# Recurrent block, windowed attention stack and full attention over 2048 tokens

A Trainium2 kernel in raw Bass, and a series of changes to it. Each change is traced through the code, then its result is given.

The kernel appends a program to each engine for every phase, and semaphore counts order the engines. In the full-attention phase each of 16 heads runs 17 steps over 16 query tiles: scores go to PSUM banks 0 to 3, transposed probabilities to banks 4 and 5, the product with the values accumulates in bank 6, and the output projection uses bank 7. The scalar engine takes exponentials and writes the high parts of the split operands, the vector engine takes maxima and writes the low parts, and GPSIMD normalises queries and keys. A `Count` starts its semaphore above zero, so that `wait(eng, n)` asks for `n` real increments and small negative `n` pass at once. The last steps of a head also lay out the next head's queries and keys in banks 0 to 3.

## The inputs

The reference program's inputs, by name, type and shape:

~~~text
L0_attn_a_x: float32 [1, 2048, 128]
L0_attn_a_hawk_norm_gamma: float32 [128]
L0_attn_a_input_w: float32 [256, 128]
L0_attn_a_conv_w: float32 [128, 1, 4]
L0_attn_a_conv_b: float32 [128]
L0_attn_a_gates_w: float32 [256, 128]
L0_attn_a_gates_b: float32 [256]
L0_attn_a_forget_base: float32 [128]
L0_attn_a_output_w: float32 [128, 128]
L0_attn_a_gmlp_norm_gamma: float32 [128]
L0_attn_a_grow_w: float32 [512, 128]
L0_attn_a_shrink_w: float32 [128, 256]
L0_attn_b_ln_w: float32 [128]
L0_attn_b_ln_b: float32 [128]
L0_attn_b_Wq: float32 [128, 1024]
L0_attn_b_Wkv: float32 [128, 2048]
L0_attn_b_q_gamma: float32 [16, 1, 64]
L0_attn_b_k_gamma: float32 [16, 1, 64]
L0_attn_b_Wo: float32 [1024, 128]
L0_ffn_Wqkv: float32 [6, 128, 3072]
L0_ffn_q_scale: float32 [6, 64]
L0_ffn_k_scale: float32 [6, 64]
L0_ffn_Wo: float32 [6, 1024, 128]
L0_ffn_ln_g: float32 [6, 128]
L0_ffn_ln_b: float32 [6, 128]
L0_ffn_W1: float32 [6, 128, 682]
L0_ffn_b1: float32 [6, 682]
L0_ffn_W2: float32 [6, 341, 128]
L0_ffn_b2: float32 [6, 128]
~~~

## The kernel

This version passes the check below. Parts that the changes do not touch are left out, as marked.

~~~python
from contextlib import ExitStack
import numpy as np
import concourse.bass as bass
from concourse import mybir
ALU = mybir.AluOpType
ACT = mybir.ActivationFunctionType
AX = mybir.AxisListType
F32 = mybir.dt.float32
F32R = mybir.dt.float32r
BF16 = mybir.dt.bfloat16
P = 128
T = 2048
NT = T // P
H = 16
DH = 64
HP = H // 2
INNER = H * DH
WIN = 32
NW = P // WIN
DEPTH = 6
GT = 4
GW = GT * P
NG = T // GW
FF = 341
FCH = [(0, 128), (128, 128), (256, 85)]
NEG = -1e30
class Signal:
    def __init__(self, sem, per_group, early=0):
        self.sem, self.per_group, self.early = sem, per_group, early
    def start(self, eng, nth):
        n = self.per_group - (self.early if nth else 0)
        if n:
            eng.sem_inc(self.sem, n)
    def wait(self, eng, turn, n):
        count = turn * self.per_group + (self.per_group + n + 1)
        if not isinstance(count, int) or count > 0:
            eng.wait_ge(self.sem, count)
class Settle:
    def __init__(self, sem):
        self.sem = sem
    def __call__(self, eng):
        eng.sem_inc(self.sem, 1)
class Chain:
    def __init__(self, sem):
        self.sem, self.n = sem, 0
    def add(self, ins):
        self.n += 1
        ins.then_inc(self.sem, 1)
    def wait(self, eng):
        eng.wait_ge(self.sem, self.n)
def build_program(nc, d, out):
    ctx = ExitStack()
    with ctx:
        semaphores = {}
        def sem(name):
            if name not in semaphores:
                semaphores[name] = ctx.enter_context(nc.semaphore(name))
            return semaphores[name]
# ... lines 59 to 61 left out
        def keep(name, shape, dt=F32):
            return ctx.enter_context(nc.sbuf_tensor(name, shape, dt))
        ps = ctx.enter_context(nc.psum_tensor("ps", [P, 8, 512], F32))
# ... lines 65 to 73 left out
        def load_common(sp):
            sp.dma_start(xtok[:], d["x"].rearrange("(t p) c -> p t c", p=P)).then_inc(loads_done, 16)
            sp.dma_start(ident[:], d["ident"]).then_inc(loads_done, 16)
        engines["sync"].append(load_common)
        def set_half(pool):
            pool.memset(minus_half[:], -0.5).then_inc(half_set, 1)
        engines["gpsimd"].append(set_half)
        def add_phase(**programs):
            for name, program in programs.items():
                engines[name].append(program)
# ... lines 84 to 92 left out
        def store(sp):
            sp.wait_ge(x_ready[4], 1)
            sp.dma_start(out.rearrange("(t p) c -> p t c", p=P), xtok[:]).then_inc(out_stored, 16)
            sp.wait_ge(out_stored, 16)
# ... lines 97 to 99 left out
        def _(eng):
            for program in engines["sync"]:
                program(eng)
        @block.scalar
        def _(eng):
            for program in engines["scalar"]:
                program(eng)
        @block.vector
        def _(eng):
            for program in engines["vector"]:
                program(eng)
        @block.gpsimd
        def _(eng):
            for program in engines["gpsimd"]:
                program(eng)
        @block.tensor
        def _(eng):
            for program in engines["tensor"]:
                program(eng)
def per_token(ap, n=P):
    return ap.unsqueeze(2).broadcast_to([P, NT, n])
# ... lines 121 to 136 left out
def layernorm_gpsimd(pool, variance_ready, rstd_ready, small, minus_half, nth=1):
    pool.wait_ge(variance_ready, nth)
    pool.tensor_tensor(small[:, 2, 0:NT], small[:, 1, 0:NT], minus_half[:, 0:NT], ALU.pow) \
        .then_inc(rstd_ready, 1)
def transpose_tiles(pe, ps, src, ident, banks, ready):
    for b, bank in enumerate(banks):
        for k in range(4):
            last = pe.transpose(ps[:, bank, k * P:(k + 1) * P], src(4 * b + k), ident[:])
        last.then_inc(ready, 1)
def build_recurrent_block(nc, ps, xtok, ident, minus_half, small, d, sem, add_phase, loaded, half_set,
                          x_next):
    with ExitStack() as mem:
        def sb(name, shape, dt=F32):
            return mem.enter_context(nc.sbuf_tensor("a_" + name, shape, dt))
# ... lines 151 to 202 left out
    def vector(v):
# ... lines 204 to 206 left out
        v.wait_ge(w_loaded, 16 * n_w)
        v.tensor_scalar(cols[:, 0:2], cols[:, 0:2], float(np.sqrt(P)), None, ALU.mult).then_inc(cols_scaled, 1)
        v.memset(z[:, 0:3], 0.0).then_inc(zpad, 1)
        c = lambda i: tiny[:, i:i + 1]
# ... lines 211 to 230 left out
        chain.wait(v)
        v.tensor_scalar(c(11), c(10), -8.0, None, ALU.mult).then_inc(softplus_done, 1)
        v.wait_ge(z_sb, 4)
        chain.add(v.tensor_scalar(zc[:], z[:, 0:T], cw[:, 0:1], CB, ALU.mult, ALU.add))
# ... lines 235 to 278 left out
    def gpsimd(pool):
        pool.wait_ge(half_set, 1)
        layernorm_gpsimd(pool, var1, rstd1, small, minus_half)
        layernorm_gpsimd(pool, var2, rstd2, small, minus_half)
        layernorm_gpsimd(pool, var3, rstd3, small, minus_half)
    def tensor(pe):
# ... lines 285 to 299 left out
        for q in range(4):
            pe.matmul(ps[:, q, :], w_out[:], hid[:, 512 * q:512 * q + 512], start=True, stop=True) \
                .then_inc(y_ps, 1)
        pe.wait_ge(y_sb, 4)
        transpose_tiles(pe, ps, lambda t: yT[:, t * P:(t + 1) * P], ident, range(4, 8), tr[1])
        pe.wait_ge(norm_ready[1], 1)
# ... lines 306 to 323 left out
    def scalar(act):
        act.wait_ge(cols_scaled, 1)
        for b in range(4):
            act.wait_ge(tr[0], b + 1)
            act.activation(nT[:, 512 * b:512 * b + 512], ps[:, b, :], ACT.Copy, scale=G1).then_inc(nT_ready[0], 1)
        act.wait_ge(absx, 1)
        act.activation(tiny[:, 2:3], tiny[:, 1:2], ACT.Exp).then_inc(expx, 1)
        for q in range(4):
            act.wait_ge(u_ps, 4 + q + 1)
            act.activation(z[:, 3 + 512 * q:3 + 512 * q + 512], ps[:, 4 + q, :], ACT.Copy).then_inc(z_sb, 1)
        for q in range(4):
            act.activation(gate[:, 512 * q:512 * q + 512], ps[:, q, :], ACT.Gelu).then_inc(gate_sb, 1)
        for m, dst, bias in ((0, forget, BF), (1, insig, BI)):
            for q in range(4):
                act.wait_ge(fg_ps, 4 * m + q + 1)
                act.activation(dst[:, 512 * q:512 * q + 512], ps[:, 4 * m + q, :], ACT.Sigmoid, bias=bias) \
                    .then_inc(sig_sb, 1)
        act.wait_ge(sig_sb, 8)
        act.wait_ge(softplus_done, 1)
        act.activation(forget[:], forget[:], ACT.Exp, scale=tiny[:, 11:12]).then_inc(alpha_sb, 1)
        act.wait_ge(one_minus, 1)
        act.activation(beta[:], beta[:], ACT.Sqrt, bias=eps6[:]).then_inc(beta_sb, 1)
        for q in range(4):
            act.wait_ge(y_ps, q + 1)
            act.activation(yT[:, 512 * q:512 * q + 512], ps[:, q, :], ACT.Copy).then_inc(y_sb, 1)
        for b in range(4):
            act.wait_ge(tr[2], b + 1)
            act.activation(nT[:, 512 * b:512 * b + 512], ps[:, b, :], ACT.Copy, scale=G2).then_inc(nT_ready[1], 1)
        for q in range(4):
            for c in range(2):
                act.wait_ge(m_ps, 2 * q + c + 1)
                if q:
                    act.wait_ge(m_u, 2 * (q - 1) + c + 1)
                act.activation(beta[:, 512 * c:512 * c + 512], ps[:, 2 * c, :], ACT.Gelu).then_inc(m_gelu, 1)
            act.wait_ge(m_out, q + 1)
            act.activation(yT[:, 512 * q:512 * q + 512], ps[:, 4 + q, :], ACT.Copy).then_inc(m_sb, 1)
    eps6 = small[:, 7, 0:1]
    eps_set = sem("a_eps_set")
    def gpsimd_eps(pool):
        pool.memset(small[:, 7, 0:1], 1e-6).then_inc(eps_set, 1)
    def scalar_all(act):
        act.wait_ge(eps_set, 1)
        scalar(act)
    add_phase(gpsimd=gpsimd_eps)
    add_phase(sync=sync, vector=vector, gpsimd=gpsimd, tensor=tensor, scalar=scalar_all)
WIDE_SLOTS = 3
NARROW_BANK = 6
def psum_orders():
    def halves(what, j, ahead=0):
        return [(what, 2 * j, ahead), (what, 2 * j + 1, ahead)]
    wide, narrow = [], []
# ... lines 375 to 387 left out
def at(index):
    return slice(index, index + 1) if isinstance(index, int) else bass.ds(index, 1)
def build_window_stack(nc, nth, chain, settle, ps, xtok, ident, identb, minus_half, small, d, sem, add_phase,
# ... lines 391 to 393 left out
    with ExitStack() as mem:
        def sb(name, shape, dt=F32):
            return mem.enter_context(nc.sbuf_tensor(f"f{nth}_" + name, shape, dt))
# ... lines 397 to 435 left out
    def signal(name, per_group, early=0):
        return Signal(sem(f"f_{name}"), per_group, early)
# ... lines 438 to 475 left out
    V_DMAS = 10
    V_TURN = 16 * V_DMAS * GT // 2
# ... lines 478 to 495 left out
    def wide_slot(use):
        i = wide_uses.index(use)
        b = 2 * (i % WIDE_SLOTS)
        return ps[:, b:b + 2, :].rearrange("p b n -> p (b n)")
    def narrow_bank(use):
        return ps[:, NARROW_BANK + narrow_uses.index(use) % 2, :]
    def wait_room(pe, turn, use):
        order, uses, step = (wide, wide_uses, WIDE_SLOTS) if use in wide_uses else (narrow, narrow_uses, 2)
        i = uses.index(use)
        what, j, ahead = order[i - step]
        released[what](pe, turn + (ahead - order[i][2] - (1 if i < step else 0)), j)
# ... lines 507 to 568 left out
    def v_keys_wait(eng, turn, j):
        eng.wait_ge(v_keys[j % 2], turn * V_TURN + (16 * V_DMAS * (j // 2 + 1) + 1))
# ... lines 571 to 580 left out
        def room():
            shifted.wait(pe, base, scored - 1)
            prod_sb.wait(pe, base, 2 * (done // 3) + min(done % 3, 2) - 1)
            v_sb.wait(pe, base, done // 3 - 1)
            qkT_sb.wait(pe, base, transposed - 1)
# ... lines 586 to 625 left out
    def transpose_qk(pe, turn, j, u):
        normed.wait(pe, turn, 2 * j + u)
        for half in range(2):
# ... lines 629 to 634 left out
            last.then_inc(qkT_ps.sem, 1)
    def scores(pe, turn, j, first_mask=None):
        wait_room(pe, turn, ("s", j))
        dst = wide_slot(("s", j))
# ... lines 639 to 652 left out
    def transpose_probabilities(pe, turn, j):
        exp_sb.wait(pe, turn, j)
        for half in range(2):
            use = ("pT", 2 * j + half)
            wait_room(pe, turn, use)
            for c in range(4):
                hp = 4 * half + c
                src = pr[j % 2][:, 2 * hp:2 * hp + 2, :].rearrange("p a b -> p (a b)")
                last = pe.transpose(narrow_bank(use)[:, c * P:(c + 1) * P], src, ident[:])
            last.then_inc(pT_ps.sem, 1)
    def attend(pe, turn, j):
        wait_room(pe, turn, ("ctx", j))
# ... lines 665 to 675 left out
    def transpose_context(pe, turn, j):
        ctx_sb.wait(pe, turn, j)
        for half in range(2):
# ... lines 679 to 683 left out
            last.then_inc(cT_ps.sem, 1)
    def project_out(pe, turn, j):
        wait_room(pe, turn, ("o", j))
        for hp in range(HP):
            if hp % 4 == 0:
                cT_sb.wait(pe, turn, 2 * j + hp // 4)
            last = pe.matmul(narrow_bank(("o", j))[:, 0:P], wo[:, hp, :], cT[:, hp, :],
                             start=(hp == 0), stop=(hp == HP - 1))
        last.then_inc(o_ps.sem, 1)
    def tensor_turn(pe, turn, layer, g):
# ... lines 694 to 697 left out
        for j in range(1, GT):
# ... lines 699 to 712 left out
            scores(pe, turn, j)
            project_out(pe, turn, j - 1)
        transpose_qk(pe, turn + 1, 0, 0)
        project(pe, turn + 1, 1, "q")
# ... lines 717 to 720 left out
        transpose_context(pe, turn, GT - 1)
        project_out(pe, turn, GT - 1)
        project(pe, turn + 1, 1, "v")
        xf_sb.wait(pe, turn, 0)
# ... lines 725 to 752 left out
    def scalar(act):
        for s in (xs_sb, xf_sb, xs_moved, xf_moved, squared, v_sb, qkT_sb, exp_sb, pT_sb, cT_sb, xnT_sb, gelu_sb):
            s.start(act, nth)
        for b in range(4):
            act.wait_ge(t0, 4 * nth + b + 1)
            act.activation(hT[:, 512 * b:512 * b + 512], ps[:, b, :], ACT.Copy).then_inc(h0, 1)
        act.wait_ge(zeroed, nth + 1)
        act.wait_ge(consts, 16 * N_CONSTS * (nth + 1))
        begin, square_of, store_v, store_q, store_k, _, _, exponentials, _ = scalar_steps(act)
        begin(base, 0)
        square_of(base, 0, 0)
        square_of(base, 0, 1)
        store_v(base, 0)
        store_q(base, 0)
        square_of(base, 1, 0)
        store_k(base, 0)
        square_of(base, 1, 1)
        store_v(base, 1)
        exponentials(base, 0)
        store_q(base, 1)
        square_of(base, 2, 0)
        with act.Fori(0, DEPTH) as layer:
            with act.Fori(0, NG) as g:
                scalar_turn(act, base + layer * NG + g, layer, g)
    def scalar_steps(act):
        def shift(turn, group, dst, moved, ready):
            if isinstance(group, int):
                factor, cols = carried[DH:P, group:group + 1], slice(group * GW, (group + 1) * GW)
            else:
                factor, cols = carried[DH:P, bass.ds(group, 1)], bass.ds(group * GW, GW)
            act.activation(dst[DH:P, 0:1], dst[DH:P, GW:GW + 1], ACT.Copy, scale=factor).then_inc(moved.sem, 1)
# ... lines 784 to 787 left out
        def square_of(turn, j, u):
            proj.wait(act, turn, 3 * j + u)
            sums.wait(act, turn, 2 * j + u - 2)
            act.activation(sq[u][:].rearrange("p a b -> p (a b)"), wide_slot(("qk"[u], j)), ACT.Square) \
                .then_inc(squared.sem, 1)
# ... lines 793 to 814 left out
        def exponentials(turn, j):
            shifted.wait(act, turn, j)
            act.activation(pr[j % 2][:], pr[j % 2][:], ACT.Exp).then_inc(exp_sb.sem, 1)
        def store_probabilities(turn, j):
            ctx_ps.wait(act, turn, j - 1)
            for half in range(2):
                pT_ps.wait(act, turn, 2 * j + half)
                act.activation(pT[:, 4 * half:4 * half + 4, :].rearrange("p a b -> p (a b)"),
                               narrow_bank(("pT", 2 * j + half)), ACT.Copy).then_inc(pT_sb.sem, 1)
# ... lines 824 to 829 left out
        def begin(turn, group):
            proj.wait(act, turn, -1)
            x2.wait(act, turn, -2)
            settle(act)
            shift(turn, group, xs, xs_moved, xs_sb)
# ... lines 835 to 841 left out
    def scalar_turn(act, turn, layer, g):
# ... lines 843 to 869 left out
        settle(act)
        act.activation(xnT[:], narrow_bank(("xn", 0)), ACT.Identity, scale=vec(0), bias=vec(1)) \
            .then_inc(xnT_sb.sem, 1)
        exponentials(turn + 1, 0)
        for c, (o, m) in enumerate(FCH):
            ff_ps.wait(act, turn, c)
            u_sb.wait(act, turn, (-1, -2, 0)[c])
            settle(act)
            act.activation(gl[0:m, c % 2, :], wide_slot(("ff", c))[0:m, 0:GW], ACT.Gelu, bias=vec(6 + c, m)) \
                .then_inc(gelu_sb.sem, 1)
        store_q(turn + 1, 1)
# ... lines 881 to 889 left out
    def vector(v):
        for s in (prod_sb, sums, normed, maxed, shifted, summed, inverted, ctx_sb, x1, bn_done, mv_done,
                  xn_sb, u_sb, x2):
            s.start(v, nth)
        v.wait_ge(x_ready, 1)
        layernorm_vector(v, chain, var0, rstd0, xtok[:], lnx, lnsq, small, nth=nth + 1)
        v.sem_inc(n0, 1)
        v.wait_ge(t0, 4 * nth + 4)
        chain.add(v.memset(carried[:], 1.0))
        chain.wait(v)
        v.memset(carried[:, 0:1], 0.0)
        v.memset(xs[:], 0.0)
        v.memset(xf[:], 0.0)
        v.memset(gains[:, DEPTH], 1.0)
        v.wait_ge(consts, 16 * N_CONSTS * (nth + 1))
        v.tensor_copy(identb[:], ident[:])
        for i in range(2):
            v.tensor_copy(masks[:, i, :].rearrange("p (a c) -> p a c", c=2 * WIN),
                          mask32[:, i:i + 1, :].broadcast_to([P, 8, 2 * WIN]))
        for buf in (vtok[0], vtok[1], vbd[0], vbd[1], kT[0], kT[1]):
            last = v.memset(buf[:], 0.0)
        last.then_inc(zeroed, 1)
        v.wait_ge(h0, 4 * nth + 4)
        v.wait_ge(consts, 16 * N_CONSTS * (nth + 1))
        vector_first_tiles(v)
        with v.Fori(0, DEPTH) as layer:
            with v.Fori(0, NG) as g:
                vector_turn(v, base + layer * NG + g, layer, g)
        exp_sb.wait(v, end, 0)
        k_prev.wait(v, end, 1)
        rotated.wait(v, end, 4)
        rinv.wait(v, end, 4)
        qkT_sb.wait(v, end, 5)
        for a in range(2):
            v_keys_wait(v, end, a)
        for b in range(4):
            v.wait_ge(back_ps, 4 * nth + b + 1)
            x4 = xtok[:, 4 * b:4 * b + 4, :].rearrange("p a c -> p (a c)")
            chain.add(v.tensor_tensor(x4, x4, ps[:, b, :], ALU.add))
        chain.wait(v)
        v.sem_inc(x_next, 1)
    def vector_steps(v):
# ... lines 932 to 940 left out
        def norms(turn, j, u):
            rinv.wait(v, turn, 2 * j + u - 4)
            v.tensor_reduce(stat[:, j % 2, u, :], sq[u][:], axis=AX.X, op=ALU.add).then_inc(sums.sem, 1)
# ... lines 944 to 949 left out
        def softmax(turn, j):
            src = wide_slot(("s", j)).rearrange("p (h c) -> p h c", c=2 * WIN)
            s_ps.wait(v, turn, j)
            v.tensor_reduce(mx[:], src, axis=AX.X, op=ALU.max).then_inc(maxed.sem, 1)
            maxed.wait(v, turn, j)
            pT_ps.wait(v, turn, 2 * j - 3)
            v.tensor_tensor(pr[j % 2][:], src, mx[:].unsqueeze(2).broadcast_to([P, H, 2 * WIN]),
                            ALU.subtract).then_inc(shifted.sem, 1)
        def sum_up(turn, j):
            exp_sb.wait(v, turn, j)
            v.tensor_reduce(rs[j % 2][:], pr[j % 2][:], axis=AX.X, op=ALU.add).then_inc(summed.sem, 1)
            summed.wait(v, turn, j)
            v.reciprocal(rs[j % 2][:], rs[j % 2][:]).then_inc(inverted.sem, 1)
        def divide(turn, j):
            ctx_ps.wait(v, turn, j)
            cT_ps.wait(v, turn, 2 * j - 1)
            inverted.wait(v, turn, j)
            v.tensor_tensor(cn[:].rearrange("p (h c) -> p h c", c=DH),
                            wide_slot(("ctx", j)).rearrange("p (h c) -> p h c", c=DH),
                            rs[j % 2][:].unsqueeze(2).broadcast_to([P, H, DH]), ALU.mult) \
                .then_inc(ctx_sb.sem, 1)
        return products, norms, normalise, softmax, sum_up, divide
# ... lines 972 to 1070 left out
    def rotate(pool, turn, j, u):
# ... lines 1072 to 1080 left out
        settle(pool)
        pool.tensor_scalar(st, st, 1e-24, None, ALU.max).then_inc(clamped.sem, 1)
        clamped.wait(pool, turn, 2 * j + u)
        pool.tensor_tensor(st, st, minus_half[:, 0:H], ALU.pow).then_inc(rinv.sem, 1)
    def previous_keys(pool, turn, j):
# ... lines 1086 to 1088 left out
        pool.tensor_scalar(kT[j % 2][:, :, :, 0:WIN], kT[1 - j % 2][:, :, :, P:P + WIN], decay[:, 0:1],
                           None, ALU.mult).then_inc(k_prev.sem, 1)
    def gpsimd_turn(pool, turn, layer, g):
        following, following_layer = (g + 1) % NG, layer + ((g + 1) // NG)
# ... lines 1093 to 1106 left out
        settle(pool)
        pool.tensor_scalar(rstd[:], mv[:, :, 1], 1e-5, None, ALU.add).then_inc(rstd_a.sem, 1)
        rstd_a.wait(pool, turn, 0)
        pool.tensor_tensor(rstd[:], rstd[:], minus_half[:, 0:GT], ALU.pow).then_inc(rstd_sb.sem, 1)
# ... lines 1111 to 1114 left out
    N_CONSTS = 3 + 2 + 3 + 6
    add_phase(sync=sync, tensor=tensor, scalar=scalar, vector=vector, gpsimd=gpsimd)
def build_full_attention(nc, settle, ps, xtok, ident, minus_half, small, d, sem, add_phase, x_ready, x_next):
    NKB = T // 512
    QG = 2
    NGR = NT // QG
    KB = NT // NKB
    PT_BANK, C_BANK, O_BANK = 4, 6, 7
    with ExitStack() as mem:
        def sb(name, shape, dt=F32):
            return mem.enter_context(nc.sbuf_tensor("b_" + name, shape, dt))
# ... lines 1126 to 1136 left out
        lnv = sb("lnv", [P, 2])
        pr = [sb(f"pr{i}", [P, T]) for i in range(2)]
        v2 = sb("v2", [P, NT, 2, 2, DH], F32R)
        p_hi = [sb(f"p_hi{i}", [P, NT, QG, P], F32R) for i in range(2)]
        p_lo = [sb(f"p_lo{i}", [P, NT, QG, P], F32R) for i in range(2)]
        mx = sb("mx", [P, 2, NKB])
        nm = sb("nm", [P, 2])
        rs = sb("rs", [P, 4, QG, NKB])
        ri = sb("ri", [P, 2, 2, QG])
        cT = sb("cT", [P, 2, QG * P])
        y = sb("y", [P, NT, P])
        ssq = sb("ssq", [P, 4 * NT])
# ... lines 1149 to 1157 left out
    N_CONSTS = 8
    class Count:
        def __init__(self, name, ahead=0):
            self.sem, self.ahead = sem("b_" + name), ahead + 1
        def start(self, eng):
            eng.sem_inc(self.sem, self.ahead)
        def wait(self, eng, n):
            eng.wait_ge(self.sem, self.ahead + n)
    qkv_ps, dup_ps = Count("qkv_ps"), Count("dup_ps")
    s_ps, pT_ps, pv_kt, o_ps = Count("s_ps"), Count("pT_ps", 2 * NKB), Count("pv", 2 * NKB), Count("o_ps", 2)
    qkv_sb, v_hi, hi_sb = Count("qkv_sb"), Count("v_hi"), Count("hi_sb")
    exp_sb, p_hi_sb, c_sb = Count("exp", 2 * NKB), Count("p_hi"), Count("c_sb", 1)
    ss_sb, v_lo, lo_sb, sq_sums = Count("ss"), Count("v_lo"), Count("lo_sb"), Count("sq_sums")
    bank_max, neg_max, p_lo_sb = Count("bank_max"), Count("neg_max"), Count("p_lo", 2)
    rsum, rrec, y_sb = Count("rsum"), Count("rrec"), Count("y", QG)
    squared, rinv_sb, qk_sb = Count("squared"), Count("rinv"), Count("qk")
    def sync(sp):
# ... lines 1175 to 1184 left out
        for pair in range(HP + 1):
# ... lines 1186 to 1188 left out
            for u in range(3):
                src = d["b_Wq"][:, hp * P:(hp + 1) * P] if u == 0 else \
                    d["b_Wkv"][:, (u - 1) * INNER + hp * P:(u - 1) * INNER + (hp + 1) * P]
                sp.dma_start(w[pair % 2][:, u, :], src).then_inc(w_ld[pair % 2], 16)
    def unit(head, i):
        return head * NT + i
    def values_steps(i):
        if i == NT:
            return [(NGR - 2, (2, 3)), (NGR - 1, (0, 1, 2, 3))]
        if i < 3:
            return []
        g = (i - 3) // 2
        return [(g, (0, 1) if i % 2 else (2, 3))] if g < NGR - 1 else []
    def result_group(i):
        return (i - 5) // 2 if i >= 5 and i % 2 else None
    def projected(i):
        return (2 * i - 2, 2 * i - 1) if 1 <= i <= NT // 2 else ()
    def tensor(pe):
        for s in (qkv_ps, dup_ps, s_ps, pT_ps, pv_kt, o_ps):
            s.start(pe)
        pe.wait_ge(normed, 1)
# ... lines 1210 to 1213 left out
        for t in range(NT):
            project_tile(pe, 0, 0, t, 4)
        for u in range(2):
            for b in range(NKB):
# ... lines 1218 to 1220 left out
        with pe.Fori(0, HP // 2) as hq:
            for e in range(2):
                pair = 2 * hq + e
                for h2 in range(2):
                    tensor_head(pe, pair, 2 * pair + h2, h2, e, hq)
    def project_tile(pe, pair, parity, t, ring):
        bank = 8 - ring + t % ring
        qkv_sb.wait(pe, pair * NT + max(t - ring + 1, 0))
        pe.matmul(ps[:, bank, 0:3 * P], xT[:, t * P:(t + 1) * P], w[parity][:].rearrange("p u c -> p (u c)"),
                  start=True, stop=True).then_inc(qkv_ps.sem, 1)
    def lay_out(pe, head, u, b):
        qk_sb.wait(pe, head * 2 + u + 1)
        if u == 0:
            exp_sb.wait(pe, unit(head, -1) * NKB + b + 1)
        else:
            lo_sb.wait(pe, head * 8 + b + 1)
        for k in range(KB):
            last = pe.transpose(ps[:, b, k * P:(k + 1) * P], twice[u][:, KB * b + k, :], ident[:])
        last.then_inc(dup_ps.sem, 1)
    def score(pe, head, i, b):
        if i:
            exp_sb.wait(pe, unit(head, i - 1) * NKB + b + 1)
        else:
            lo_sb.wait(pe, head * 8 + 4 + b + 1)
        pe.matmul(ps[:, b, :], q2[:, i * P:(i + 1) * P], k_hi[:, 512 * b:512 * b + 512], start=True, stop=False)
        pe.matmul(ps[:, b, :], q2[:, i * P:(i + 1) * P], k_lo[:, 512 * b:512 * b + 512],
                  start=False, stop=True).then_inc(s_ps.sem, 1)
    def transpose_probabilities(pe, head, i, b):
        n = unit(head, i) * NKB + b
        exp_sb.wait(pe, n + 1)
        p_lo_sb.wait(pe, n - 1)
        for k in range(KB):
            last = pe.transpose(ps[:, PT_BANK + b % 2, k * P:(k + 1) * P],
                                pr[i % 2][:, (KB * b + k) * P:(KB * b + k + 1) * P], ident[:])
        last.then_inc(pT_ps.sem, 1)
    def times_values(pe, head, h2, g, b):
        if b == 0:
            c_sb.wait(pe, head * NGR + g)
        p_lo_sb.wait(pe, unit(head, QG * g + QG - 1) * NKB + b + 1)
        for k in range(KB):
            t = KB * b + k
            for part in (p_hi[g % 2], p_lo[g % 2]):
                last = pe.matmul(ps[:, C_BANK, 0:QG * P], v2[:, t, h2].rearrange("p r c -> p (r c)"),
                                 part[:, t].rearrange("p a b -> p (a b)"),
                                 start=(t == 0 and part is p_hi[g % 2]),
                                 stop=(t == NT - 1 and part is p_lo[g % 2]))
        last.then_inc(pv_kt.sem, 1)
    def project_out(pe, head, g, copied):
        c_sb.wait(pe, head * NGR + g + 1)
        y_sb.wait(pe, (head * NGR + g) * QG)
        qkv_sb.wait(pe, copied)
        settle(pe)
        for r in range(QG):
            last = pe.matmul(ps[:, O_BANK, r * P:(r + 1) * P], cT[:, g % 2, r * P:(r + 1) * P],
                             wo[:, at(head), :].rearrange("p a n -> p (a n)"), start=True, stop=True)
        last.then_inc(o_ps.sem, 1)
    def tensor_head(pe, pair, head, h2, e, hq):
        if h2:
            pe.wait_ge(w_ld[1 - e], (hq + e) * 48 + 48)
            settle(pe)
        for i in range(NT + 1):
            values = [(g, b) for g, banks in values_steps(i) for b in banks]
            tiles = projected(i) if h2 else ()
            copied = (pair + 1) * NT + (min(2 * i, NT) if h2 else 0)
            def ahead(b):
                if i + 1 < NT:
                    score(pe, head, i + 1, b)
                elif i + 1 == NT:
                    lay_out(pe, head + 1, 0, b)
                else:
                    lay_out(pe, head + 1, 1, b)
            def values_piece():
                if values:
                    times_values(pe, head, h2, *values.pop(0))
            if h2 == 0 and i == 3:
                v_lo.wait(pe, pair + 1)
            def transpose_bank(i, b):
                if 0 <= i < NT:
                    transpose_probabilities(pe, head, i, b)
            if i == NT:
                transpose_bank(i - 1, 2)
            ahead(0)
            if i == NT:
                transpose_bank(i - 1, 3)
            else:
                transpose_bank(i - 1, 2)
            ahead(1)
            if i < NT:
                transpose_bank(i - 1, 3)
            if tiles:
                y_sb.wait(pe, (head * NGR + max((i - 4) // 2, 0)) * QG)
                project_tile(pe, pair + 1, 1 - e, tiles[0], 1)
            ahead(2)
            transpose_bank(i, 0)
            ahead(3)
            if tiles:
                project_tile(pe, pair + 1, 1 - e, tiles[1], 1)
            transpose_bank(i, 1)
            values_piece()
            if result_group(i) is not None and i < NT:
                project_out(pe, head, result_group(i), copied)
            while len(values) > (2 if i == NT else 0):
                values_piece()
            if i == NT:
                for b in range(NKB):
                    score(pe, head + 1, 0, b)
                project_out(pe, head, NGR - 2, copied)
                values_piece()
                values_piece()
        copied = (pair + 1) * NT + (NT if h2 else 0)
        project_out(pe, head, NGR - 1, copied)
    def scalar(act):
        for s in (qkv_sb, v_hi, hi_sb, exp_sb, p_hi_sb, c_sb):
            s.start(act)
        act.wait_ge(consts, 16 * N_CONSTS)
        for b in range(4):
            act.wait_ge(xT_ps, b + 1)
            act.activation(xT[:, 512 * b:512 * b + 512], ps[:, b, :], ACT.Identity, scale=lnv[:, 0:1],
                           bias=lnv[:, 1:2]).then_inc(xT_sb, 1)
        for t in range(NT):
            copy_tile(act, 0, t, 4)
        act.wait_ge(gam_set, 1)
        for u in range(2):
            for b in range(NKB):
                high_of(act, 0, u, b)
        with act.Fori(0, HP // 2) as hq:
            for e in range(2):
                for h2 in range(2):
                    scalar_head(act, 2 * hq + e, 2 * (2 * hq + e) + h2, h2)
    def copy_tile(act, pair, t, ring):
        if t == 0:
            qk_sb.wait(act, pair * 4)
            v_lo.wait(act, pair)
        qkv_ps.wait(act, pair * NT + t + 1)
        act.activation(qkv[:, t, :], ps[:, 8 - ring + t % ring, 0:3 * P], ACT.Copy).then_inc(qkv_sb.sem, 1)
    def gain(u, head, rows=slice(0, P)):
        return gam[rows, u, at(head)]
    def high_of(act, head, u, b):
        dup_ps.wait(act, head * 8 + 4 * u + b + 1)
        settle(act)
        act.activation((q2, k_hi)[u][:, 512 * b:512 * b + 512], ps[:, b, :], ACT.Copy,
                       scale=gain(u, head)).then_inc(hi_sb.sem, 1)
    def high_parts(act, head, i, b):
        g = i // QG
        pT_ps.wait(act, unit(head, i) * NKB + b + 1)
        pv_kt.wait(act, (head * NGR + g - 2) * NKB + b + 1)
        act.activation(p_hi[g % 2][:, KB * b:KB * b + KB, i % QG, :],
                       ps[:, PT_BANK + b % 2, :].rearrange("p (a c) -> p a c", c=P), ACT.Copy) \
            .then_inc(p_hi_sb.sem, 1)
    def store_result(act, head, g):
        pv_kt.wait(act, (head * NGR + g) * NKB + NKB)
        o_ps.wait(act, head * NGR + g - 1)
        act.activation(cT[:, g % 2, :], ps[:, C_BANK, 0:QG * P], ACT.Copy).then_inc(c_sb.sem, 1)
    def scalar_head(act, pair, head, h2):
        for i in range(NT + 1):
            tiles = projected(i) if h2 else ()
            g = result_group(i)
            def exponentials(b):
                if i < NT:
                    neg_max.wait(act, unit(head, i) + 1)
                    pT_ps.wait(act, unit(head, i - 1) * NKB)
                    act.activation(pr[i % 2][:, 512 * b:512 * b + 512], ps[:, b, :], ACT.Exp,
                                   bias=nm[:, i % 2:i % 2 + 1],
                                   accum_out=rs[:, i // QG % 4, i % QG, b:b + 1]).then_inc(exp_sb.sem, 1)
            exponentials(0)
            exponentials(1)
            if i:
                high_parts(act, head, i - 1, 2)
            if g is not None and i < NT:
                store_result(act, head, g)
            if tiles:
                copy_tile(act, pair + 1, tiles[0], 1)
            exponentials(2)
            if i:
                high_parts(act, head, i - 1, 3)
            exponentials(3)
            if i == 0 and h2 == 0:
                pv_kt.wait(act, head * NGR * NKB)
                qkv_sb.wait(act, pair * NT + NT)
                act.activation(v2[:, :, :, 0, :], qkv[:, :, 2 * P:].rearrange("p t (h c) -> p t h c", c=DH),
                               ACT.Copy).then_inc(v_hi.sem, 1)
            if i < NT:
                high_parts(act, head, i, 0)
            if tiles:
                copy_tile(act, pair + 1, tiles[1], 1)
            if i < NT:
                high_parts(act, head, i, 1)
            if i + 1 >= NT:
                for b in range(NKB):
                    high_of(act, head + 1, i + 1 - NT, b)
        store_result(act, head, NGR - 2)
        store_result(act, head, NGR - 1)
    def vector(v):
        for s in (ss_sb, v_lo, lo_sb, sq_sums, bank_max, neg_max, p_lo_sb, rsum, rrec, y_sb):
            s.start(v)
        v.wait_ge(x_ready, 1)
        layernorm_vector(v, chain, var1, rstd1, xtok[:], lnx, lnsq, small)
        layernorm_vector(v, chain, var2, rstd2, lnx, lnx, lnsq, small)
        v.sem_inc(normed, 1)
        v.memset(y[:], 0.0)
        v.memset(gam[:, :, H:], 0.0)
        v.memset(half[:], -0.5).then_inc(half_set, 1)
        v.wait_ge(consts, 16 * N_CONSTS)
        v.tensor_scalar(gam[:, :, 0:H], gam[:, :, 0:H], 8.0, None, ALU.mult).then_inc(gam_set, 1)
        v.wait_ge(gam_set, 1)
        for c in range(4):
            sum_squares(v, 0, c)
        mean_squares(v, 0)
        for u in range(2):
            for b in range(NKB):
                low_of(v, 0, u, b)
        for b in range(NKB):
            maximum(v, 0, 0, b)
        with v.Fori(0, HP // 2) as hq:
            for e in range(2):
                for h2 in range(2):
                    vector_head(v, 2 * hq + e, 2 * (2 * hq + e) + h2, h2)
        qk_sb.wait(v, 4 * HP + 2)
        y_sb.wait(v, H * NT)
        chain.add(v.tensor_tensor(xtok[:], xtok[:], y[:], ALU.add))
        chain.wait(v)
        v.sem_inc(x_next, 1)
    def sum_squares(v, pair, c):
        squared.wait(v, pair * 4 + c + 1)
        if c == 0:
            rinv_sb.wait(v, pair)
        v.tensor_reduce(ssq[:, 16 * c:16 * c + 16],
                        square[:, 4 * c:4 * c + 4, :].rearrange("p t (h c) -> p (t h) c", c=DH),
                        axis=AX.X, op=ALU.add).then_inc(sq_sums.sem, 1)
    def mean_squares(v, pair):
        sq_sums.wait(v, pair * 4 + 4)
        v.tensor_scalar(ssq[:], ssq[:], 1.0 / DH, 1e-8, ALU.mult, ALU.add).then_inc(ss_sb.sem, 1)
    def low_of(v, head, u, b):
        hi_sb.wait(v, head * 8 + 4 * u + b + 1)
        rows = slice(DH, P) if u == 0 else slice(0, P)
        hi, lo = (q2, q2) if u == 0 else (k_hi, k_lo)
        cols = slice(512 * b, 512 * b + 512)
        v.scalar_tensor_tensor(lo[rows, cols], ps[rows, b, :], gain(u, head, rows), hi[rows, cols].bitcast(F32),
                               ALU.mult, ALU.subtract).then_inc(lo_sb.sem, 1)
    def low_parts(v, head, i, b):
        p_hi_sb.wait(v, unit(head, i) * NKB + b + 1)
        where = (slice(None), slice(KB * b, KB * b + KB), i % QG)
        g = i // QG
        v.tensor_tensor(p_lo[g % 2][where], ps[:, PT_BANK + b % 2, :].rearrange("p (a c) -> p a c", c=P),
                        p_hi[g % 2][where].bitcast(F32), ALU.subtract).then_inc(p_lo_sb.sem, 1)
    def maximum(v, head, i, b):
        s_ps.wait(v, unit(head, i) * NKB + b + 1)
        v.tensor_reduce(mx[:, i % 2, b:b + 1], ps[:, b, :], axis=AX.X, op=ALU.max).then_inc(bank_max.sem, 1)
        if b == NKB - 1:
            bank_max.wait(v, unit(head, i) * NKB + NKB)
            exp_sb.wait(v, unit(head, i - 1) * NKB)
            v.tensor_reduce(nm[:, i % 2:i % 2 + 1], mx[:, i % 2, :], axis=AX.X, op=ALU.max,
                            negate=True).then_inc(neg_max.sem, 1)
    def add_result(v, head, g):
        gn = head * NGR + g
        sums, inverse = ri[:, g % 2, 0, :], ri[:, g % 2, 1, :]
        exp_sb.wait(v, unit(head, QG * g + QG) * NKB)
        v.tensor_reduce(sums, rs[:, g % 4], axis=AX.X, op=ALU.add).then_inc(rsum.sem, 1)
        rsum.wait(v, gn + 1)
        v.reciprocal(inverse, sums).then_inc(rrec.sem, 1)
        rrec.wait(v, gn + 1)
        y_sb.wait(v, gn * QG)
        o_ps.wait(v, gn + 1)
        for r in range(QG):
            t = QG * g + r
            v.scalar_tensor_tensor(y[:, t, :], ps[:, O_BANK, r * P:(r + 1) * P], inverse[:, r:r + 1],
                                   y[:, t, :], ALU.mult, ALU.add).then_inc(y_sb.sem, 1)
    def vector_head(v, pair, head, h2):
        for i in range(NT + 1):
            g = result_group(i)
            for b in range(NKB):
                if i + 1 < NT:
                    maximum(v, head, i + 1, b)
                if i and b in (1, 2):
                    low_parts(v, head, i - 1, b + 1)
            if i == 0 and h2 == 0:
                v_hi.wait(v, pair + 1)
                v.tensor_tensor(v2[:, :, :, 1, :], qkv[:, :, 2 * P:].rearrange("p t (h c) -> p t h c", c=DH),
                                v2[:, :, :, 0, :].bitcast(F32), ALU.subtract).then_inc(v_lo.sem, 1)
            if i < NT:
                low_parts(v, head, i, 0)
                low_parts(v, head, i, 1)
            if g is not None and i < NT:
                add_result(v, head, g)
            if h2 and i in (4, 6, 8, 10):
                sum_squares(v, pair + 1, (i - 4) // 2)
            if h2 and i == 10:
                mean_squares(v, pair + 1)
            if i + 1 >= NT:
                for b in range(NKB):
                    low_of(v, head + 1, i + 1 - NT, b)
        for b in range(NKB):
            maximum(v, head + 1, 0, b)
        add_result(v, head, NGR - 2)
        add_result(v, head, NGR - 1)
    def gpsimd(pool):
        for s in (squared, rinv_sb, qk_sb):
            s.start(pool)
        layernorm_gpsimd(pool, var1, rstd1, small, minus_half)
        layernorm_gpsimd(pool, var2, rstd2, small, minus_half)
        pool.wait_ge(half_set, 1)
        norms(pool, 0)
        normalise(pool, 0, 0)
        with pool.Fori(0, HP) as pair:
            normalise(pool, 2 * pair + 1, 1)
            norms(pool, pair + 1)
            normalise(pool, 2 * pair + 2, 0)
    def norms(pool, pair):
        dup_ps.wait(pool, pair * 16)
        for c in range(4):
            qkv_sb.wait(pool, pair * NT + 4 * c + 4)
            part = qkv[:, 4 * c:4 * c + 4, 0:2 * P]
            pool.tensor_tensor(square[:, 4 * c:4 * c + 4, :], part, part, ALU.mult).then_inc(squared.sem, 1)
        ss_sb.wait(pool, pair + 1)
        pool.tensor_tensor(rinv[:], ssq[:], half[:], ALU.pow).then_inc(rinv_sb.sem, 1)
        rinv_sb.wait(pool, pair + 1)
    def normalise(pool, head, h2):
        for u in range(2):
            dup_ps.wait(pool, head * 8 - 4 + 4 * u if h2 else head * 8)
            first = u * P + DH * h2
            pool.tensor_tensor(
# ... lines 1542 to 1546 left out
def shape_constants():
    half = np.arange(0, DH, 2, dtype=np.float32)
    inv_freq = (1.0 / np.float32(10000.0) ** (half / np.float32(DH))).astype(np.float32)
    t = np.arange(T, dtype=np.float32)
    freqs = (t[:, None] * inv_freq[None, :]).astype(np.float32)
    cos, sin = np.cos(freqs.astype(np.float64)), np.sin(freqs.astype(np.float64))
    base = ((half + np.float32(0.4 * DH)) / np.float32(1.4 * DH)).astype(np.float64)
    power = (np.arange(T) % P - P // 2) / (WIN // 2)
    scale = base[None, :] ** power[:, None]
    tabs = np.zeros((T, 2, 2, DH))
    for u, s in enumerate((8.0 * scale, 1.0 / scale)):
# ... lines 1558 to 1560 left out
    i = np.arange(P) % WIN
    key = np.arange(2 * WIN)[None, :] - WIN
    masked = (key > i[:, None]) | (key < i[:, None] - WIN)
    general = np.where(masked, NEG, 0.0)
    first = np.where(masked | ((np.arange(P)[:, None] < WIN) & (key < 0)), NEG, 0.0)
    masks = np.stack([first, general], 1)
    decay = np.tile(np.concatenate([base, base]) ** (P / (WIN // 2)), 2)[:, None]
# ... lines 1568 to 1571 left out
def kernel(**inputs):
# ... lines 1573 to 1593 left out
    d = {k: nc.dram_tensor("in_" + k, v.shape, mybir.dt.from_np(v.dtype), kind="ExternalInput").ap()
         for k, v in arrays.items()}
    out = nc.dram_tensor("out", (T, P), F32, kind="ExternalOutput").ap()
# ... lines 1597 to 1600 left out
~~~

## The check

Each version is built for the chip and then run in the instruction-level simulator with its race detector on. The run must end, and the outputs must be finite and agree with the reference within bounds. A version can fail by a data race (a PSUM bank conflict among them), a semaphore race, a deadlock, NaN or inf, wrong values, a read of memory that it has not written, or a refusal by the build. The simulator fills memory that was never written with NaN and refuses most reads of bytes that still belong to an earlier tile.

## Change 1, to the kernel above

~~~diff
--- before.py
+++ after.py
@@ -1253,18 +1253,19 @@
             last = pe.transpose(ps[:, PT_BANK + b % 2, k * P:(k + 1) * P],
                                 pr[i % 2][:, (KB * b + k) * P:(KB * b + k + 1) * P], ident[:])
         last.then_inc(pT_ps.sem, 1)
-    def times_values(pe, head, h2, g, b):
+    def times_values(pe, head, h2, g, b, part_of_bank):
         if b == 0:
             c_sb.wait(pe, head * NGR + g)
         p_lo_sb.wait(pe, unit(head, QG * g + QG - 1) * NKB + b + 1)
-        for k in range(KB):
+        for k in (0, 1) if part_of_bank == 0 else (2, 3):
             t = KB * b + k
             for part in (p_hi[g % 2], p_lo[g % 2]):
                 last = pe.matmul(ps[:, C_BANK, 0:QG * P], v2[:, t, h2].rearrange("p r c -> p (r c)"),
                                  part[:, t].rearrange("p a b -> p (a b)"),
                                  start=(t == 0 and part is p_hi[g % 2]),
                                  stop=(t == NT - 1 and part is p_lo[g % 2]))
-        last.then_inc(pv_kt.sem, 1)
+        if part_of_bank:
+            last.then_inc(pv_kt.sem, 1)
     def project_out(pe, head, g, copied):
         c_sb.wait(pe, head * NGR + g + 1)
         y_sb.wait(pe, (head * NGR + g) * QG)
@@ -1279,7 +1280,7 @@
             pe.wait_ge(w_ld[1 - e], (hq + e) * 48 + 48)
             settle(pe)
         for i in range(NT + 1):
-            values = [(g, b) for g, banks in values_steps(i) for b in banks]
+            values = [(g, b, part) for g, banks in values_steps(i) for b in banks for part in range(2)]
             tiles = projected(i) if h2 else ()
             copied = (pair + 1) * NT + (min(2 * i, NT) if h2 else 0)
             def ahead(b):
@@ -1325,9 +1326,8 @@
                 for b in range(NKB):
                     score(pe, head + 1, 0, b)
                 project_out(pe, head, NGR - 2, copied)
-                values_piece()
-                values_piece()
-        copied = (pair + 1) * NT + (NT if h2 else 0)
+                for _ in range(4):
+                    values_piece()
         project_out(pe, head, NGR - 1, copied)
     def scalar(act):
         for s in (qkv_sb, v_hi, hi_sb, exp_sb, p_hi_sb, c_sb):
@@ -1376,40 +1376,46 @@
             tiles = projected(i) if h2 else ()
             g = result_group(i)
             def exponentials(b):
-                if i < NT:
-                    neg_max.wait(act, unit(head, i) + 1)
-                    pT_ps.wait(act, unit(head, i - 1) * NKB)
-                    act.activation(pr[i % 2][:, 512 * b:512 * b + 512], ps[:, b, :], ACT.Exp,
-                                   bias=nm[:, i % 2:i % 2 + 1],
-                                   accum_out=rs[:, i // QG % 4, i % QG, b:b + 1]).then_inc(exp_sb.sem, 1)
+                neg_max.wait(act, unit(head, i) + 1)
+                pT_ps.wait(act, unit(head, i - 1) * NKB)
+                act.activation(pr[i % 2][:, 512 * b:512 * b + 512], ps[:, b, :], ACT.Exp,
+                               bias=nm[:, i % 2:i % 2 + 1],
+                               accum_out=rs[:, i // QG % 4, i % QG, b:b + 1]).then_inc(exp_sb.sem, 1)
+            def high_before(b):
+                if i:
+                    high_parts(act, head, i - 1, b)
+            if i == NT:
+                high_before(2)
+                high_of(act, head + 1, 1, 0)
+                high_of(act, head + 1, 1, 1)
+                high_before(3)
+                store_result(act, head, NGR - 2)
+                high_of(act, head + 1, 1, 2)
+                high_of(act, head + 1, 1, 3)
+                store_result(act, head, NGR - 1)
+                continue
             exponentials(0)
             exponentials(1)
-            if i:
-                high_parts(act, head, i - 1, 2)
-            if g is not None and i < NT:
+            high_before(2)
+            if g is not None:
                 store_result(act, head, g)
             if tiles:
                 copy_tile(act, pair + 1, tiles[0], 1)
             exponentials(2)
-            if i:
-                high_parts(act, head, i - 1, 3)
+            high_before(3)
             exponentials(3)
             if i == 0 and h2 == 0:
                 pv_kt.wait(act, head * NGR * NKB)
                 qkv_sb.wait(act, pair * NT + NT)
                 act.activation(v2[:, :, :, 0, :], qkv[:, :, 2 * P:].rearrange("p t (h c) -> p t h c", c=DH),
                                ACT.Copy).then_inc(v_hi.sem, 1)
-            if i < NT:
-                high_parts(act, head, i, 0)
+            high_parts(act, head, i, 0)
             if tiles:
                 copy_tile(act, pair + 1, tiles[1], 1)
-            if i < NT:
-                high_parts(act, head, i, 1)
-            if i + 1 >= NT:
+            high_parts(act, head, i, 1)
+            if i == NT - 1:
                 for b in range(NKB):
-                    high_of(act, head + 1, i + 1 - NT, b)
-        store_result(act, head, NGR - 2)
-        store_result(act, head, NGR - 1)
+                    high_of(act, head + 1, 0, b)
     def vector(v):
         for s in (ss_sb, v_lo, lo_sb, sq_sums, bank_max, neg_max, p_lo_sb, rsum, rrec, y_sb):
             s.start(v)
@@ -1488,6 +1494,14 @@
     def vector_head(v, pair, head, h2):
         for i in range(NT + 1):
             g = result_group(i)
+            if i == NT:
+                low_parts(v, head, i - 1, 2)
+                low_of(v, head + 1, 1, 0)
+                low_of(v, head + 1, 1, 1)
+                low_parts(v, head, i - 1, 3)
+                low_of(v, head + 1, 1, 2)
+                low_of(v, head + 1, 1, 3)
+                continue
             for b in range(NKB):
                 if i + 1 < NT:
                     maximum(v, head, i + 1, b)
@@ -1497,18 +1511,17 @@
                 v_hi.wait(v, pair + 1)
                 v.tensor_tensor(v2[:, :, :, 1, :], qkv[:, :, 2 * P:].rearrange("p t (h c) -> p t h c", c=DH),
                                 v2[:, :, :, 0, :].bitcast(F32), ALU.subtract).then_inc(v_lo.sem, 1)
-            if i < NT:
-                low_parts(v, head, i, 0)
-                low_parts(v, head, i, 1)
-            if g is not None and i < NT:
+            low_parts(v, head, i, 0)
+            low_parts(v, head, i, 1)
+            if i == NT - 1:
+                for b in range(NKB):
+                    low_of(v, head + 1, 0, b)
+            if g is not None:
                 add_result(v, head, g)
             if h2 and i in (4, 6, 8, 10):
                 sum_squares(v, pair + 1, (i - 4) // 2)
             if h2 and i == 10:
                 mean_squares(v, pair + 1)
-            if i + 1 >= NT:
-                for b in range(NKB):
-                    low_of(v, head + 1, i + 1 - NT, b)
         for b in range(NKB):
             maximum(v, head + 1, 0, b)
         add_result(v, head, NGR - 2)
~~~

The change splits each bank of `times_values` into two halves and reorders the vector work at `i == NT - 1` and the scalar and vector work at `i == NT`. Two things are to be checked: whether every wait in the new `i == NT` order of `scalar_head` is met by tensor work not queued behind that order's own results, and whether `pv_kt` still rises once per finished bank.

At `i == NT` the scalar engine opens with `high_before(2)`, fed by `transpose_bank(i - 1, 2)`, the tensor engine's first step. The two `high_of` calls need `ahead(0)` and `ahead(1)`. Between those stands only the bank-3 transpose, which waits for exponentials and for `low_parts` of bank 1, both from step 15; the lay-outs' `lo_sb` comes from step 15 too. `store_result(act, head, NGR - 2)` needs bank 3 of group 6, the fourth piece, and the fifth is the first to wait on `c_sb` for that store. The last store needs pieces queued behind `score` and `project_out`. Their `lo_sb` follows `high_of` calls ahead of that store, and their `y_sb` comes from `add_result` of step 15. No wait closes on itself.

Part 0 takes `k` 0 and 1, part 1 takes 2 and 3, and only part 1 reaches `last.then_inc(pv_kt.sem, 1)`. Matmuls complete in program order (the Trainium skill, "TensorE: Matmul & The Clock Gate"), so that increment covers all eight. Steps 3 to 15 issue 52 pieces and step 16 issues 10 + 2: 64 pieces, 32 increments per head.

Verdict: it passes the check.

Result: the version passed the check.

## Change 2, on top of change 1

~~~diff
--- before.py
+++ after.py
@@ -1298,31 +1298,37 @@
             def transpose_bank(i, b):
                 if 0 <= i < NT:
                     transpose_probabilities(pe, head, i, b)
-            if i == NT:
+            if i < NT:
                 transpose_bank(i - 1, 2)
-            ahead(0)
-            if i == NT:
+                ahead(0)
+                ahead(1)
                 transpose_bank(i - 1, 3)
+                if tiles:
+                    y_sb.wait(pe, (head * NGR + max((i - 4) // 2, 0)) * QG)
+                    project_tile(pe, pair + 1, 1 - e, tiles[0], 1)
+                values_piece()
+                ahead(2)
+                transpose_bank(i, 0)
+                ahead(3)
+                if tiles:
+                    project_tile(pe, pair + 1, 1 - e, tiles[1], 1)
+                transpose_bank(i, 1)
+                values_piece()
+                if result_group(i) is not None:
+                    project_out(pe, head, result_group(i), copied)
+                values_piece()
+                values_piece()
             else:
                 transpose_bank(i - 1, 2)
-            ahead(1)
-            if i < NT:
+                ahead(0)
+                ahead(1)
+                for _ in range(4):
+                    values_piece()
                 transpose_bank(i - 1, 3)
-            if tiles:
-                y_sb.wait(pe, (head * NGR + max((i - 4) // 2, 0)) * QG)
-                project_tile(pe, pair + 1, 1 - e, tiles[0], 1)
-            ahead(2)
-            transpose_bank(i, 0)
-            ahead(3)
-            if tiles:
-                project_tile(pe, pair + 1, 1 - e, tiles[1], 1)
-            transpose_bank(i, 1)
-            values_piece()
-            if result_group(i) is not None and i < NT:
-                project_out(pe, head, result_group(i), copied)
-            while len(values) > (2 if i == NT else 0):
-                values_piece()
-            if i == NT:
+                ahead(2)
+                ahead(3)
+                for _ in range(4):
+                    values_piece()
                 for b in range(NKB):
                     score(pe, head + 1, 0, b)
                 project_out(pe, head, NGR - 2, copied)
~~~

The change reorders `tensor_head`, placing half-bank pieces of `times_values` between the transposes and the `ahead` calls, with a separate `i == NT` branch. Two things are to be checked: whether `store_result` for `NGR - 2` can run before `times_values` of `NGR - 1` waits on `c_sb`, and whether the fixed `values_piece` calls issue every entry of `values` in each iteration.

At `i == NT` the list `values` begins with four half pieces of group 6, banks 2 and 3. With `b` not 0 they skip `c_sb`, and their `p_lo_sb` counts belong to unit 13. The bank-3 transpose follows, then `ahead(2)`, `ahead(3)` and the first piece of group 7, which waits for `c_sb` at `head * NGR + 7`. The scalar engine reaches that store through `high_before(2)`, two `high_of` calls fed by `ahead(0)` and `ahead(1)`, and `high_before(3)` fed by the transpose. The store's own `pv_kt` count is raised by the fourth piece. All of these precede group 7 on the tensor queue.

For odd `i` from 5 to 15 the first piece, now ahead of `ahead(2)`, also waits on a store. The scalar engine issues that store after `exponentials(0)`, `exponentials(1)` and `high_before(2)`, which need the previous step's scores and this step's first transpose.

Steps 0 to 2 have no entries. Steps 3 to 15 have two banks times two parts, four entries, against 1 + 1 + 2 calls. Step 16 has six banks, twelve entries, against 4 + 4 + 4 calls. Each list empties.

Verdict: it passes the check.

Result: the version passed the check.

## Change 3, to the kernel above

~~~diff
--- before.py
+++ after.py
@@ -1297,31 +1297,37 @@
             def transpose_bank(i, b):
                 if 0 <= i < NT:
                     transpose_probabilities(pe, head, i, b)
-            if i == NT:
+            if i < NT:
                 transpose_bank(i - 1, 2)
-            ahead(0)
-            if i == NT:
+                ahead(0)
+                ahead(1)
                 transpose_bank(i - 1, 3)
+                if tiles:
+                    y_sb.wait(pe, (head * NGR + max((i - 4) // 2, 0)) * QG)
+                    project_tile(pe, pair + 1, 1 - e, tiles[0], 1)
+                values_piece()
+                ahead(2)
+                transpose_bank(i, 0)
+                ahead(3)
+                if tiles:
+                    project_tile(pe, pair + 1, 1 - e, tiles[1], 1)
+                transpose_bank(i, 1)
+                values_piece()
+                if result_group(i) is not None:
+                    project_out(pe, head, result_group(i), copied)
+                values_piece()
+                values_piece()
             else:
                 transpose_bank(i - 1, 2)
-            ahead(1)
-            if i < NT:
+                ahead(0)
+                ahead(1)
+                for _ in range(4):
+                    values_piece()
                 transpose_bank(i - 1, 3)
-            if tiles:
-                y_sb.wait(pe, (head * NGR + max((i - 4) // 2, 0)) * QG)
-                project_tile(pe, pair + 1, 1 - e, tiles[0], 1)
-            ahead(2)
-            transpose_bank(i, 0)
-            ahead(3)
-            if tiles:
-                project_tile(pe, pair + 1, 1 - e, tiles[1], 1)
-            transpose_bank(i, 1)
-            values_piece()
-            if result_group(i) is not None and i < NT:
-                project_out(pe, head, result_group(i), copied)
-            while len(values) > (2 if i == NT else 0):
-                values_piece()
-            if i == NT:
+                ahead(2)
+                ahead(3)
+                for _ in range(4):
+                    values_piece()
                 for b in range(NKB):
                     score(pe, head + 1, 0, b)
                 project_out(pe, head, NGR - 2, copied)
~~~

The change reorders `tensor_head` with a separate `i == NT` branch, issuing up to four whole-bank entries of `values` before `transpose_bank(i - 1, 3)`. Two things are to be checked: whether each entry of `values` is issued exactly once before its `pv_kt` count is needed, and whether the `c_sb` wait of group `NGR - 1` can be met before that transpose is issued.

`values` holds two whole-bank entries in steps 3 to 15 and six at `i == NT`: banks 2 and 3 of group 6, then banks 0 to 3 of group 7. The calls number four per step and ten at the end, and `if values:` makes the surplus empty, so each entry is named once.

At `i == NT` the first four calls therefore take group 6 banks 2 and 3, then group 7 banks 0 and 1, all ahead of `transpose_bank(i - 1, 3)`. Take head 0. The third call runs `c_sb.wait(pe, head * NGR + g)` with `g` 7, so it needs seven stores. The odd steps 5 to 15 have made six. The seventh is `store_result(act, head, NGR - 2)`, behind the scalar loop.

Inside that loop's last step the scalar engine passes `high_parts(act, head, i - 1, 2)` and then meets `high_parts(act, head, i - 1, 3)`, which needs 15 * 4 + 4 = 64 counts of `pT_ps`. The tensor engine has issued 63. The 64th is the bank-3 transpose, queued behind the piece that waits for the seventh store. Each engine waits for the other, and the run cannot end.

Verdict: it deadlocks.

Result: the version deadlocked.

~~~text
DeadlockException: Deadlock detected!
simulate(): machine quiescent with 6 timeline(s) still parked — deadlock:
  Core 0: ACT waits for PE, PE waits for ACT.
  The program has branches, so an instruction said to be still to come may never run.
  Core 0: ACT is stuck at I-2083 (EventSemaphore, just before kernel.py:1373): b_pT_ps (Sem225) is 72 and must be >= 73. PE I-11119 (Matmult, kernel.py:1253) adds 1 on each pass of its loop, and PE is stuck in that loop at I-12414; 255 more instructions would add to it.
  Core 0: PE is stuck at I-12414 (EventSemaphore, just before kernel.py:1263): b_c_sb (Sem233) is 8 and must be >= 9. ACT I-1566 (Activation, kernel.py:1379) adds 1 on each pass of its loop, and ACT is stuck in that loop at I-2083; 31 more instructions would add to it.
[cut]
~~~

## Change 4, on top of change 2

~~~diff
--- before.py
+++ after.py
@@ -1517,17 +1517,18 @@
                 v_hi.wait(v, pair + 1)
                 v.tensor_tensor(v2[:, :, :, 1, :], qkv[:, :, 2 * P:].rearrange("p t (h c) -> p t h c", c=DH),
                                 v2[:, :, :, 0, :].bitcast(F32), ALU.subtract).then_inc(v_lo.sem, 1)
-            low_parts(v, head, i, 0)
-            low_parts(v, head, i, 1)
-            if i == NT - 1:
-                for b in range(NKB):
-                    low_of(v, head + 1, 0, b)
-            if g is not None:
+            if i < NT:
+                low_parts(v, head, i, 0)
+                low_parts(v, head, i, 1)
+            if g is not None and i < NT:
                 add_result(v, head, g)
             if h2 and i in (4, 6, 8, 10):
                 sum_squares(v, pair + 1, (i - 4) // 2)
             if h2 and i == 10:
                 mean_squares(v, pair + 1)
+            if i + 1 >= NT:
+                for b in range(NKB):
+                    low_of(v, head + 1, i + 1 - NT, b)
         for b in range(NKB):
             maximum(v, head + 1, 0, b)
         add_result(v, head, NGR - 2)
~~~

The change moves the vector engine's `low_of` calls for `u = 0` at `i == NT - 1` behind `add_result`, restoring the earlier guards. Two things are to be checked: whether the `o_ps` count that `add_result` awaits arrives without tensor work that needs the delayed `lo_sb`, and whether each `low_of` still runs once per head, `u` and bank given the `continue` at `i == NT`.

At `i == NT - 1` `add_result` handles group 5 and waits for `o_ps` at `head * NGR + 6`, which `project_out(pe, head, result_group(i), copied)` raises in the tensor engine's step 15. Ahead of it there stand four `lay_out` calls with `u == 0`, whose branch waits on `exp_sb`; transposes that need `low_parts` up to unit 14; and two pieces of group 6, bank 0, which need the store of group 5. The scalar engine issues that store before `exponentials(2)` of the same step. The projection's own `y_sb` count comes from `add_result` of group 4, in step 13. `lo_sb` of the next head is awaited in `lay_out` with `u == 1` and in `score` with `i` 0, both in step 16. The vector engine thus leaves `add_result` and then issues the four calls.

At step 15 `low_of(v, head + 1, i + 1 - NT, b)` gives `u` 0 for four banks. At step 16 the branch above issues `u` 1 for four banks, and its `continue` skips the restored line. That is eight per head, in the order 0 to 3 for each `u`, as the waits `head * 8 + 4 + b + 1` count them.

Verdict: it passes the check.

Result: the version passed the check.

## Change 5, to the kernel above

~~~diff
--- before.py
+++ after.py
@@ -1488,6 +1488,14 @@
     def vector_head(v, pair, head, h2):
         for i in range(NT + 1):
             g = result_group(i)
+            if i == NT:
+                low_parts(v, head, i - 1, 2)
+                low_of(v, head + 1, 1, 0)
+                low_of(v, head + 1, 1, 1)
+                low_parts(v, head, i - 1, 3)
+                low_of(v, head + 1, 1, 2)
+                low_of(v, head + 1, 1, 3)
+                continue
             for b in range(NKB):
                 if i + 1 < NT:
                     maximum(v, head, i + 1, b)
~~~

The change gives `vector_head` its own `i == NT` branch, which interleaves two `low_parts` calls with four `low_of` calls and then continues. Two things are to be checked: whether `hi_sb` for the first two `low_of` calls can arrive while `low_parts` of bank 3 is outstanding, and whether the `continue` leaves every other step of that iteration issued exactly as often as needed.

At `i == NT` the scalar queue holds `high_parts` of banks 2 and 3, then four `high_of` calls. The bank-3 `high_parts` waits for its transpose and for bank 3 of group 5, multiplied in step 14. That transpose waits with `p_lo_sb.wait(pe, n - 1)`, where `n - 1` is `unit(head, 15) * NKB + 2`: `low_parts` of bank 1, issued in step 15. The lay-outs behind `high_of` wait for `low_of` with `u` 0, also step 15. So `hi_sb` for banks 0 and 1 rises while `low_parts` of bank 3 is outstanding. Within the head that result is awaited by the product of group 7, bank 3, which stands behind the next head's `score` calls.

Without the branch, step 16 takes no `maximum`, since `i + 1 < NT` is false. It issues `low_parts` at `b` 1 and 2, has no result group because 16 is even, and ends with four `low_of` calls with `u` 1. The branch issues the same two and four, each kind in its old order, so the counts of `p_lo_sb` and `lo_sb` keep their meaning. Step 16 is the loop's last, so the `maximum` and `add_result` calls after it still run.

Verdict: it passes the check.

Result: the version passed the check.
